# A change to a kernel

A Trainium2 kernel in raw Bass. Each change is traced through the code before it is run; then its result is given, and at the end why.

## The inputs

From the reference program:

~~~python
kernel_name = 'mk_vit_tower_d2_tok_img256_r4_578780'
~~~

The reference program's inputs, by name, type and shape:

~~~text
x: float32 [4, 1, 1024, 64]
L0_tok_d_gamma_batched: float32 [1024, 1024]
L0_tok_Wq: float32 [64, 64]
L0_tok_bq: float32 [64]
L0_tok_Wk: float32 [64, 64]
L0_tok_bk: float32 [64]
L0_tok_Wv: float32 [64, 64]
L0_tok_bv: float32 [64]
L0_tok_Wo: float32 [64, 64]
L0_tok_bo: float32 [64]
L0_tok_prelu_a: float32 []
L0_attn_ln_gamma: float32 [64]
L0_attn_ln_beta: float32 [64]
L0_attn_Wq: float32 [64, 64]
L0_attn_bq: float32 [64]
L0_attn_Wk: float32 [64, 64]
L0_attn_bk: float32 [64]
L0_attn_Wv: float32 [64, 64]
L0_attn_bv: float32 [64]
L0_attn_Wpos: float32 [64, 64]
L0_attn_u_bias: float32 [4, 16]
L0_attn_v_bias: float32 [4, 16]
L0_attn_Wout: float32 [64, 64]
L0_attn_bout: float32 [64]
L0_ffn_ln1_w: float32 [64]
L0_ffn_ln2_w: float32 [64]
L0_ffn_wq: float32 [64, 64]
L0_ffn_wk: float32 [32, 64]
L0_ffn_wv: float32 [32, 64]
L0_ffn_wo: float32 [64, 64]
L0_ffn_router_w: float32 [8, 64]
L0_ffn_w1: float32 [8, 170, 64]
L0_ffn_w2: float32 [8, 64, 170]
L0_ffn_w3: float32 [8, 170, 64]
L1_attn_W: float32 [64, 64]
L1_attn_b: float32 [64]
L1_ffn_Wg: float32 [64, 8]
L1_ffn_bg: float32 [8]
L1_ffn_W1: float32 [8, 64, 256]
L1_ffn_b1: float32 [8, 256]
L1_ffn_W2: float32 [8, 256, 64]
L1_ffn_b2: float32 [8, 64]
~~~

## The kernel

This version passes the check below. Parts that the changes do not touch are left out, as marked.

~~~python
from contextlib import ExitStack
import numpy as np
import concourse.bass as bass
from concourse import mybir
from concourse.alu_op_type import AluOpType as ALU
F32 = mybir.dt.float32
F32R = mybir.dt.float32r
BF16 = mybir.dt.bfloat16
F16 = mybir.dt.float16
I32 = mybir.dt.int32
U32 = mybir.dt.uint32
ACT = mybir.ActivationFunctionType
X = mybir.AxisListType.X
P = 128
B, T, D = 4, 1024, 64
NC = T // P
HALF = 512
H, DH = 4, 16
E = 8
# ... lines 20 to 41 left out
PROJECTIONS = [("tok_q", 2 * D), ("tok_k", 2 * D), ("tok_v", D), ("tok_o", D), ("v", D), ("out", D), ("cosine_v", D),
               ("gelu_gate", E), ("causal_o", D), ("causal_v", 2 * DH), ("router", E), ("affine", 4)]
COLUMNS = [("identity", P), ("parts", 3), ("prelu", 1), ("b1", NG)]
# ... lines 45 to 71 left out
def build(nc, t, out):
    with ExitStack() as ctx:
        def sb(name, shape, dt=F32):
            return ctx.enter_context(nc.sbuf_tensor(name, shape, dt))
        sems = {}
        def sem(name):
            if name not in sems:
                sems[name] = ctx.enter_context(nc.semaphore(name))
            return sems[name]
        turn_cos, turn_sin = sb("turn_cos", [P, T]), sb("turn_sin", [P, T])
        columns = sb("columns_sb", [P, sum(w for _, w in COLUMNS)])
        view = parts_of(columns, COLUMNS)
        ident, parts, prelu, b1e = (view[n] for n in ("identity", "parts", "prelu", "b1"))
# ... lines 85 to 88 left out
        projections = sb("projections_sb", [D + 1, sum(w for _, w in PROJECTIONS)])
        view = parts_of(projections, PROJECTIONS)
        tok_w = {n: view["tok_" + n] for n in "qkvo"}
        wv_b, wout_b, w_d, wg_e = (view[n] for n in ("v", "out", "cosine_v", "gelu_gate"))
# ... lines 93 to 99 stand in the diff
        m_lo = region[0:D, LO].rearrange("p (w q n) -> p w q n", w=2, q=NQ)
        m_hi = region[:, HI][:, 0:2 * NQ * P].rearrange("p (w q n) -> p w q n", w=2, q=NQ)
        m_down = region[:, HI][:, 2 * NQ * P:3 * NQ * P].rearrange("p (q n) -> p q n", q=NQ)
        e_lo = region[0:D, 0:NG * P].rearrange("p (q n) -> p q n", q=NG)
# ... lines 104 to 107 left out
                (("m_lo", (D, 2 * NQ * P)), ("m_hi", (P, 3 * NQ * P)), ("e_lo", (D, NG * P)), ("e_hi", (P, 2 * NG * P)))}
        exponents = sb("exponents", [P, len(EXPONENTS), NC])
        lowest = sb("lowest", [P, NC, E])
        first_key = sb("first_key", [P, E])
# ... lines 112 to 118 stand in the diff
        area = sb("area", [P, 6 * T + 8])
        assert nc.sbuf_base == base + 4 * (6 * T + 8)
        def at(name, offset, shape, dt=F32R):
            return nc.alloc_sbuf_tensor_at(name, shape, dt, offset=base + 4 * offset)
# ... lines 123 to 134 left out
        stack_a = probsT[:].rearrange("p a b t -> p (a b t)")
# ... lines 136 to 138 left out
        vb16 = big[0:DH, at16:at16 + H]
        wpos = big[0:DH, at16 + H:at16 + H + H * 4 * D].rearrange("d (h m) -> d h m", h=H)
        pe_raw = big[:, 3072:3072 + 2 * T].rearrange("p (a t) -> p a t", a=2)
        at64 = 3072 + 2 * T
# ... lines 143 to 148 stand in the diff
        work = sb("work", [P, T])
        top8 = sb("top8", [P, NC, 8])
        cut = sb("cut", [P, 21, NC])
        repeat = sb("repeat", [1, 1], I32)
        nmax = sb("nmax", [P, 32])
        rsum = sb("rsum", [P, 32])
        h = sb("h", [P, NC, D])
        xc_at = -(-nc.sbuf_base // 32) * 32
        xc = sb("xc", [P, NC, D])
# ... lines 158 to 163 stand in the diff
        bases, roots = st[:, 4:6], st[:, 6:8]
        gl = sb("gl", [P, 5, NC, E])
        gates = sb("gates", [P, NC, E])
        gs = sb("gs", [P, 3, NC])
        S = [ctx.enter_context(nc.psum_tensor(f"scores{i}", [P, T], F32)) for i in range(2)]
        R = [ctx.enter_context(nc.psum_tensor(f"ring{i}", [P, HALF], F32)) for i in range(2)]
        C = [ctx.enter_context(nc.psum_tensor(f"context{i}", [P, HALF], F32)) for i in range(2)]
        def f(ap):
            return ap.bitcast(F32)
# ... lines 173 to 179 left out
        a_q_hi, a_q_lo, a_keys = (stack_a[:, k * T:(k + 1) * T] for k in range(3))
        rounded_wide = rounded[:].rearrange("p a t -> p (a t)")
        a_k_hi = rounded_wide
        c_stack = q2[:, 0, :], q2[:, 1, :], q2_late[:, 0, :]
        d_hi, d_lo, d_stack = q1[:, 0, 0:T], q1[:, 1, 0:T], q2_late[:, 1, :]
        x_stack = rounded[:].rearrange("p a t -> p (a t)")
# ... lines 186 to 190 left out
        raw_e_down = work[:]
        e_hi_made = big[:, 6 * T:6 * T + NG * P].bitcast(F32R)
        e_lo_made = stack_a[0:D, 0:NG * P]
# ... lines 194 to 198 left out
        below = [work[:], nc.alloc_sbuf_tensor_at("below", [P, T], F32, offset=rounded_at)[:]]
# ... lines 200 to 205 left out
        def half(j):
            return slice(j * HALF, (j + 1) * HALF)
# ... lines 208 to 213 left out
        with nc.Block() as block:
            zeroed, loaded, made = sem("zeroed"), sem("loaded"), sem("made")
            fills = [(f(v_pad[:]), 0.0)]
            fills += [(fm[D:D + 1, :], 1.0), (fm2[D:D + 1, :], 1.0)]
            fills += [(exponents[:, i], value) for i, value in enumerate(EXPONENTS)] + [(lowest[:], -3.0e38)]
            fills += [(first_key[:, e:e + 1], float(E - e)) for e in range(E)]
            @block.gpsimd
            def _(pool):
                for n, (where, value) in enumerate(fills):
# ... lines 223 to 237 left out
            def _(sp):
# ... lines 239 to 247 left out
                load(fm[0:D, :], t["xT"][0])
# ... lines 249 to 274 left out
            def _(dve):
                for i, (hi, src, lo) in enumerate(up_parts):
                    dve.wait_ge(sem("weights_hi"), i + 1)
                    nc.vector.tensor_tensor(lo, src[0:D, :], f(hi[0:D, :]), ALU.subtract).then_inc(sem("weights_lo"), 1)
                for i, (dst, src) in enumerate(down_parts):
                    hi, lo = both_halves(dst)
                    dve.wait_ge(sem("weights_hi"), i + 3)
                    nc.vector.tensor_tensor(lo, src.rearrange("p (q n) -> p q n", n=D), f(hi), ALU.subtract)\
# ... lines 283 to 285 left out
                def step(ins):
                    ins.then_inc(made, 1)
                    n[0] += 1
                    dve.wait_ge(made, n[0])
                bqv = wqT_b[:, :, D:D + 1].rearrange("d h o -> d (h o)")
                step(nc.vector.tensor_tensor(bqv, bqv, vb16, ALU.add))
                step(nc.vector.tensor_scalar(wqT_b[:], wqT_b[:], 0.125, None, ALU.mult))
                step(nc.vector.tensor_tensor(qk_raw[D:D + 1, 0, :], qk_raw[D:D + 1, 0, :], u_row[D:D + 1, :], ALU.add))
# ... lines 294 to 302 left out
                for k in range(3):
                    if k < 2:
                        src = wqk_raw[:, 0:D].rearrange("m (g t d) -> m t g d", g=2, t=2)[:, k]
                    else:
                        src = wqk_raw[:, D:D + 2 * DH].rearrange("m (g d) -> m g d", g=2)
                    src = src.rearrange("m g (o d) -> m g o d", o=1)
                    out_ = qk_c[:, k].rearrange("m x (g k d) -> m x g k d", g=2, k=DUP)
# ... lines 310 to 315 stand in the diff
                    step(nc.vector.tensor_copy(hi[:], pe_raw[:, i, :]))
                    for b in range(2):
                        step(nc.vector.tensor_tensor(low[0:D, b, :], pe_raw[0:D, i, :], f(hi[0:D, :]), ALU.subtract))
                for hh in range(H):
                    dve.wait_ge(sem("posw_ready"), hh + 1)
                    nc.vector.tensor_copy(posw[:, hh, :], R[hh % 2][0:D + 1, 0:4 * D]).then_inc(sem("posw_copied"), 1)
            @block.tensor
            def _(pe):
                pe.wait_ge(made, 2)
                for hh in range(H):
                    if hh >= 2:
                        pe.wait_ge(sem("posw_copied"), hh - 1)
                    nc.tensor.matmul(R[hh % 2][0:D + 1, 0:4 * D], wqT_b[:, hh, :], wpos[:, hh, :],
                                     start=True, stop=True).then_inc(sem("posw_ready"), 1)
        class Attend:
            def __init__(self, name, groups, causal=False, prep=False):
# ... lines 332 to 336 left out
                self.t_at = {s[1:]: i for i, s in enumerate(x for x in self.steps if x[0] == "T")}
                self.ring = [s for s in self.steps if s[0] in "TF"]
                self.slot = {s: k for k, s in enumerate(self.ring)}
                self.wide = [s for s in self.steps if s[0] in "SP"]
                self.turn = {s: k for k, s in enumerate(self.wide)}
# ... lines 342 to 345 left out
            def wait_slot(self, eng, k):
# ... lines 347 to 349 left out
                if kind == "T":
                    eng.wait_ge(self.s("lo"), self.t_at[(x, j)] + 1)
# ... lines 352 to 360 left out
            def bank(self, *step):
# ... lines 362 to 364 left out
            def tensor(self, pe, scores, values, fix=None, prepare=None, make_values=None, after_scores=None):
                for kind, x, j in self.steps:
                    if after_scores and (kind, x, j) == ("T", 0, 0):
                        after_scores()
                    if kind == "P":
                        self.wait_wide(pe, self.turn[(kind, x, j)])
                        prepare(x, j, self.bank(kind, x, j)).then_inc(self.s("prep"), 1)
                    elif kind == "S":
                        self.wait_wide(pe, self.turn[(kind, x, j)])
                        ins = scores(x)
                        if fix is None:
                            ins.then_inc(self.s("scores"), 1)
                    elif kind == "V":
                        make_values()
                    elif kind == "F":
                        self.wait_slot(pe, self.slot[(kind, x, j)])
                        fix(x, R[self.slot[(kind, x, j)] % 2]).then_inc(self.s("scores"), 1)
                    elif kind == "T":
# ... lines 383 to 386 left out
                        for a in range(w // P, 4):
                            ins = nc.tensor.transpose(R[k % 2][:, chunk(a)], probs[:, x % 2, a, chunk(j)], ident[:])
                        ins.then_inc(self.s("turned"), 1)
                    else:
# ... lines 391 to 395 left out
                        pe.wait_ge(self.s("hi"), m + 1)
                        nc.tensor.matmul(C[x % 2][:, w:HALF], values(x, j), probsT[:, 0, m % SPLIT, w:HALF],
                                         start=(x < 2 and j == 0), stop=False, skip_group_check=True)
                        pe.wait_ge(self.s("lo"), m + 1)
# ... lines 400 to 402 left out
            def take_hi(self, act, x, j):
# ... lines 404 to 407 left out
                nc.scalar.activation(probsT[:, 0, m % SPLIT, w:HALF], R[k % 2][:, w:HALF], ACT.Copy)\
                    .then_inc(self.s("hi"), 1)
            def take_lo(self, dve, x, j):
                m, k, w = self.t_at[(x, j)], self.slot[("T", x, j)], self.width(x, j)
                dve.wait_ge(self.s("hi"), m + 1)
                nc.vector.tensor_tensor(probsT[:, 1, m % SPLIT, w:HALF], R[k % 2][:, w:HALF],
                                        f(probsT[:, 0, m % SPLIT, w:HALF]), ALU.subtract).then_inc(self.s("lo"), 1)
            def n_products(self):
                return len(self.t_at)
        AB = Attend("B", 2 * H, prep=True)
# ... lines 418 to 420 left out
        with nc.Fori(0, B) as seq:
            with nc.Block() as block:
                @block.sync
                def _(sp):
# ... lines 425 to 445 left out
                    sp.dma_start(fm[0:D, :], t["xT"][bass.ds(seq + 1, 1)].rearrange("o d t -> (o d) t"))\
# ... lines 447 to 459 left out
                def _(pool):
                    def hidden_lo(name, rounds):
                        for n in range(rounds):
# ... lines 463 to 467 left out
                            nc.gpsimd.tensor_tensor(probsT[:, 1, n % SPLIT, :], hidden[:, n % 3, :],
                                                    f(probsT[:, 0, n % SPLIT, :]), ALU.subtract)\
                                .then_inc(sem(f"{name}_lo"), 1)
                    for n, (k, p) in enumerate(POWERS):
# ... lines 472 to 474 left out
                        if n == 0:
                            for i, pad in enumerate((f(q1[:, :, T:T + 1]), f(q2_late[0:D, :, T - 1:T]))):
# ... lines 477 to 479 left out
                        if n == 0:
                            turned = sem("B_prep_pool")
                            for hh in range(H):
# ... lines 483 to 486 left out
                                nc.gpsimd.tensor_tensor(work[:], cosb[:, 0, :], cosb[:, 1, :], ALU.add).then_inc(turned, 1)
                                pool.wait_ge(turned, 2 * hh + 1)
                                pool.wait_ge(sem("B_prep_act"), 3 * hh + 2)
                                nc.gpsimd.tensor_tensor(q1[D:P, hh % 2, 0:T], work[D:P, :], f(rounded_wide[D:P, :]), ALU.subtract)\
# ... lines 491 to 507 left out
                def _(pe):
                    mm = nc.tensor.matmul
                    def project(dst, w, src, k, done):
                        for j in range(2):
                            ins = mm(dst(j), w, src[0:k, half(j)], start=True, stop=True)
                        ins.then_inc(done, 1)
                    def by_token(dst, src, w, k, n, done):
# ... lines 515 to 520 stand in the diff
                        ins.then_inc(done, 1)
                    def normalise(x):
                        pe.wait_ge(sem(f"{x}_recip"), 1)
                        for i in range(NC):
                            ins = nc.tensor.transpose(S[0][0:D, chunk(i)], work[:, i * D:(i + 1) * D], ident[:])
                        ins.then_inc(sem(f"{x}_spread"), 1)
                    project(lambda j: S[0][:, half(j)], tok_w["q"][:], fm, D + 1, sem("A_q"))
                    project(lambda j: S[1][:, half(j)], tok_w["k"][:], fm, D + 1, sem("A_k"))
                    by_token(R[0], fm, tok_w["v"][:], D + 1, D, sem("A_v"))
                    pe.wait_ge(sem("A_q_hi"), 1)
                    pe.wait_ge(sem("A_split"), 2)
                    for s in range(NC + 1):
                        if s < NC:
                            if s >= 2:
                                pe.wait_ge(sem("A_gated"), s - 1)
                            for j in range(2):
                                mm(S[s % 2][:, half(j)], a_keys[:, chunk(s)], a_q_hi[:, half(j)],
                                   start=True, stop=False)
                                ins = mm(S[s % 2][:, half(j)], a_keys[:, chunk(s)], a_q_lo[:, half(j)],
                                         start=False, stop=True)
                            ins.then_inc(sem("A_scores"), 1)
                        if s >= 1:
# ... lines 543 to 545 left out
                            for j in range(2):
                                ins = mm(C[j][0:D, :], v_tok[:, s - 1, :], probs[:, 0, (s - 1) % 2, half(j)],
                                         start=(s == 1), stop=(s == NC))
                            ins.then_inc(sem("A_products"), 1)
                    pe.wait_ge(sem("A_mix_copied"), 2)
                    by_token(R[1], fm2, tok_w["o"][:], D + 1, D, sem("A_out"))
# ... lines 552 to 554 left out
                    def prepare_b(hh, k, bank):
                        w = posw[:, hh, k * P:(k + 1) * P] if k < 2 else qkw[:, hh].rearrange("m a n -> m (a n)")
                        for j in range(2):
                            ins = mm(bank[:, half(j)], w, fm[:, half(j)], start=True, stop=True)
                        return ins
                    def late_scores(dst, b, i, j0, j1):
                        mm(dst, q1[:, b, i * P + 1:(i + 1) * P + 1], k1_late[:, j0:j1], start=True, stop=False,
                           skip_group_check=True)
                        return mm(dst, q2_late[:, b, chunk(i)], k2_late[:, b, j0:j1], start=False, stop=True,
                                  skip_group_check=True)
                    def scores_b(n):
                        hh, i = n // NC, n % NC
                        b, bank = hh % 2, AB.bank("S", n, 0)
# ... lines 568 to 575 left out
                        for j0, j1 in ((0, min(edge, HALF)), (HALF, edge)):
                            if j1 > j0:
                                mm(bank[:, j0:j1], q1[:, b, chunk(i)], k1[:, j0:j1], start=True, stop=False,
                                   skip_group_check=True)
                                mm(bank[:, j0:j1], q2[:, b, chunk(i)], k2[:, b, j0:j1], start=False, stop=True,
                                   skip_group_check=True)
                        for j0, j1 in ((edge, HALF), (max(edge, HALF), T)):
                            if j1 > j0:
                                late_scores(bank[:, j0:j1], b, i, j0, j1)
                    def fix_b(n, bank):
                        hh, i = n // NC, n % NC
                        b, j1 = hh % 2, min((i + 1) * P + 2, T)
                        late_scores(bank[:, 0:j1 - i * P], b, i, i * P, j1)
                        return mm(bank[:, 256:256 + j1 - i * P], q2[D:P, b, chunk(i)], k2[D:P, b, i * P:j1],
                                  start=True, stop=True, skip_group_check=True)
                    AB.tensor(pe, scores_b, lambda x, j: v_pad[:, j, x // 2, :], fix_b, prepare_b,
                              lambda: by_token(C[0], fm, wv_b[:], D + 1, D, sem("B_v")))
                    normalise("B")
                    pe.wait_ge(sem("B_context"), 2)
# ... lines 595 to 610 stand in the diff
                        for j0, j1 in ((0, min(edge, HALF)), (HALF, edge)):
                            if j1 > j0:
                                mm(S[n % 2][:, j0:j1], c_stack[hh % 2][rows, chunk(i)], c_stack[2][rows, j0:j1],
# ... lines 614 to 620 stand in the diff
                    by_token(R[0], fm2, wo_c[:], D, D, sem("C_out"))
                    pe.wait_ge(sem("normalised"), 3)
                    turn(xn, sem("x_turned"))
                    pe.wait_ge(sem("M_fm"), 2)
                    by_token(R[0], fm, router[:], D, E, sem("M_logits"))
                    def spread_gates(name):
                        pe.wait_ge(sem(f"{name}_gates"), 1)
                        for c in range(NC):
                            ins = nc.tensor.transpose(C[c // 4][0:E, chunk(c % 4)], gates[:, c, :], ident[:])
                        ins.then_inc(sem(f"{name}_gates_turned"), 1)
                    def spread(name, n, q, j):
                        mm(R[n % 2][:], gate_rows[:, q, :], gate_stack[:, half(j)], start=True, stop=True)\
                            .then_inc(sem(f"{name}_spread_gate"), 1)
                    def down(name, m, per_half, weights):
                        j, q = m // per_half, m % per_half
                        pe.wait_ge(sem(f"{name}_lo"), m + 1)
                        mm(C[j][:], weights[:, q, :], probsT[:, 0, m % SPLIT, :], start=(q == 0), stop=False,
                           skip_group_check=True)
                        if name == "E" and q == 0:
# ... lines 640 to 648 stand in the diff
                            for c in range(4 * j, 4 * j + 4):
                                ins = nc.tensor.transpose(S[0][:, c * D:(c + 1) * D], context_sum[:, chunk(c)], ident[0:D, 0:D])
                        ins.then_inc(sem(f"{name}_by_token"), 1)
                    def gate_and_up(n):
                        if n >= 2:
                            pe.wait_ge(sem("M_hidden"), n - 1)
                        for w, done in enumerate((sem("M_gate"), sem("M_up"))):
                            up(S[n % 2][:, half(w)], m_lo[:, w, n % NQ, :], m_hi[:, w, n % NQ, :], n // NQ).then_inc(done, 1)
# ... lines 657 to 675 left out
                    turn(f_tok, sem("x_turned"))
                    pe.wait_ge(sem("D_fm"), 1)
                    by_token(R[0], fm, w_d[:], D + 1, D, sem("D_v"))
                    pe.wait_ge(sem("D_unit_x"), 2)
                    for c in range(NC):
                        ins = nc.tensor.transpose(S[0][:, chunk(c)], work[:, chunk(c)], ident[:])
                    ins.then_inc(sem("D_turned_unit"), 1)
                    pe.wait_ge(sem("D_unit_split"), 2)
                    pe.wait_ge(sem("D_unit_hi"), 1)
                    def every_row():
                        pe.wait_ge(sem("D_ok"), 1)
                        mm(S[0][0:1, 0:1], all_rows, exponents[:, 2, 0:1], start=True, stop=True)\
                            .then_inc(sem("D_all_ok"), 1)
                    def scores_d(n):
                        for j in range(2):
                            mm(S[n % 2][:, half(j)], d_stack[:, chunk(n)], d_hi[:, half(j)], start=True, stop=False)
                            ins = mm(S[n % 2][:, half(j)], d_stack[:, chunk(n)], d_lo[:, half(j)],
                                     start=False, stop=True)
                        return ins
                    AD.tensor(pe, scores_d, lambda x, j: v_d[:, j, :], after_scores=every_row)
                    pe.wait_ge(sem("D_context"), 2)
                    for c in range(NC):
                        ins = nc.tensor.transpose(S[0][:, c * D:(c + 1) * D], context_sum[:, chunk(c)], ident[0:D, 0:D])
                    ins.then_inc(sem("D_by_token"), 1)
                    pe.wait_ge(sem("normalised"), 5)
                    turn(f_tok, sem("x_turned"))
                    pe.wait_ge(sem("E_fm"), 2)
                    by_token(R[0], fm, wg_e[:], D + 1, E, sem("E_logits"))
                    def up_e(n):
                        if n >= 4:
                            pe.wait_ge(sem("E_activated"), n - 3)
                        up(S[n // 2 % 2][:, half(n % 2)], e_lo[:, n % NG, :], e_hi[:, n % NG, :], n // NG)\
# ... lines 708 to 726 left out
                def _(act):
                    fn = nc.scalar.activation
                    def copy(dst, src):
                        return fn(dst, src, ACT.Copy)
                    def softmax_of(att, width):
                        scored = []
                        def exponential():
                            if scored:
# ... lines 735 to 740 left out
                                fn(probs[:, g % 2, a, 0:w], att.bank("S", x, 0)[:, 0:w], ACT.Exp, bias=nmax[:, x:x + 1],
                                   accum_out=rsum[:, x:x + 1])\
                                    .then_inc(att.s("probs"), 1)
                        for kind, x, j in att.steps:
                            if kind == "S":
                                exponential()
                                if att is AB and x % NC == 4:
# ... lines 748 to 764 left out
                    copy(toks(v_tok[:]), R[0][:]).then_inc(sem("A_v_copied"), 1)
                    act.wait_ge(sem("A_products"), NC)
                    for j in range(2):
                        copy(fm2[0:D, half(j)], C[j][0:D, :]).then_inc(sem("A_mix_copied"), 1)
                    act.wait_ge(sem("x_turned"), 1)
                    fn(fm[0:D, :], S[0][0:D, :], ACT.Identity, bias=affine[:, 1:2], scale=affine[:, 0:1])\
                        .then_inc(sem("B_fm"), 1)
                    def values_hi(x, width, group):
                        for hh in range(H):
                            src = C[0][:, 0:NC * width].rearrange("p (c d) -> p c d", d=width)
# ... lines 775 to 778 left out
                    def round_turned():
                        if turned_due:
                            hh = turned_due.pop()
                            act.wait_ge(sem("B_prep_pool"), 2 * hh + 1)
                            copy(q1[0:D, hh % 2, 0:T], work[0:D, :]).then_inc(sem("B_prep_act"), 1)
                            if hh:
                                act.wait_ge(sem("B_prep_dve"), 4 * hh)
                            copy(rounded_wide[D:P, :], work[D:P, :]).then_inc(sem("B_prep_act"), 1)
                    def prepare_b(hh, k):
# ... lines 788 to 791 left out
                        elif k == 2:
                            act.wait_ge(sem("B_prep"), PREP * hh + k + 1)
                            act.wait_ge(sem("B_prep_pool"), 2 * hh + 2)
                            copy(rounded_wide, AB.bank("P", hh, k)[:]).then_inc(sem("B_prep_act"), 1)
                    softmax_of(AB, lambda n: T)
                    def context(x):
                        act.wait_ge(sem(f"{x}_products"), {"B": AB, "C": AC, "D": AD}[x].n_products())
                        for j in range(2):
# ... lines 800 to 810 stand in the diff
                    context("C")
                    act.wait_ge(sem("x_turned"), 3)
                    fn(fm[0:D, :], S[0][0:D, :], ACT.Identity, scale=affine[:, 3:4]).then_inc(sem("M_fm"), 1)
                    fn(x_stack[0:D, :], S[0][0:D, :], ACT.Identity, scale=affine[:, 3:4]).then_inc(sem("M_fm"), 1)
                    act.wait_ge(sem("M_shifted"), 1)
                    fn(gl[:, 1], gl[:, 1], ACT.Exp).then_inc(sem("M_exp"), 1)
                    def gates_hi(name):
                        act.wait_ge(sem(f"{name}_gates_turned"), 1)
                        act.wait_ge(sem(f"{name}_cleared"), 1)
                        for j in range(2):
                            copy(gate_stack[0:E, half(j)], C[j][0:E, :]).then_inc(sem(f"{name}_gates_hi"), 1)
# ... lines 822 to 826 left out
                    def experts_sum(name, per_half):
                        for j in range(2):
                            act.wait_ge(sem(f"{name}_down"), per_half * (j + 1))
                            copy(context_sum[:, half(j)], C[j][D:P, :]).then_inc(sem(f"{name}_sum_copied"), 1)
                    for n in range(2 * NQ + 1):
                        if n < 2 * NQ:
# ... lines 833 to 835 left out
                            fn(activated[:, n % 3, :], S[n % 2][:, half(0)], ACT.Silu).then_inc(sem("M_silu"), 1)
# ... lines 837 to 842 left out
                    copy(fm[0:D, :], S[0][0:D, :]).then_inc(sem("D_fm"), 1)
                    act.wait_ge(sem("D_v"), 1)
                    copy(v_d[:, :, 0:D], R[0][:].rearrange("p (c d) -> p c d", d=D)).then_inc(sem("D_v_hi"), 1)
                    act.wait_ge(sem("D_turned_unit"), 1)
                    copy(d_hi, S[0][:]).then_inc(sem("D_unit_hi"), 1)
                    for x in range(NC):
                        act.wait_ge(AD.s("scores"), x + 1)
                        fn(probs[:, x // 4, x % 4, :], S[x % 2][:], ACT.Copy, accum_out=sums[:, x:x + 1])\
# ... lines 851 to 855 left out
                    for k in range(COUNTS):
                        act.wait_ge(sem("D_threshold"), k + 1)
                        for x in range(BY_VECTOR, NC):
                            if k == 0 and x == BY_VECTOR:
                                act.wait_ge(sem("D_halved"), NC - BY_VECTOR)
                            fn(unread[:, 3 + x - BY_VECTOR, :], halved[x], ACT.Sign, bias=threshold[k % 2][:, x:x + 1],
                               scale=-1.0, accum_out=count[:, x:x + 1]).then_inc(sem("D_signs"), 1)
                    def sparse_exp(x):
                        act.wait_ge(AD.s("sparse"), x + 1)
                        row = probs[:, x // 4, x % 4, :]
                        fn(row, row, ACT.Exp, accum_out=rsum[:, x:x + 1]).then_inc(AD.s("probs"), 1)
# ... lines 867 to 875 left out
                    copy(fm[0:D, :], S[0][0:D, :]).then_inc(sem("E_fm"), 1)
                    copy(x_stack[0:D, :], S[0][0:D, :]).then_inc(sem("E_fm"), 1)
                    act.wait_ge(sem("E_shifted"), 1)
                    fn(gl[:, 1], gl[:, 1], ACT.Exp).then_inc(sem("E_exp"), 1)
                    for n in range(2 * NG + 1):
                        if n < 2 * NG:
# ... lines 882 to 884 left out
                            fn(activated[:, n % 3, :], S[n // 2 % 2][:, half(n % 2)], ACT.Gelu, bias=b1e[:, n % NG:n % NG + 1])\
                                .then_inc(sem("E_activated"), 1)
                        if n == 0:
                            act.wait_ge(sem("E_gates_turned"), 1)
                            for j in range(2):
                                copy(fm2[0:E, half(j)], C[j][0:E, :]).then_inc(sem("E_gates_copied"), 1)
# ... lines 891 to 895 left out
                def _(dve):
                    v = nc.vector
                    own, n_own = sem("dve_own"), [0]
                    def step(ins):
                        ins.then_inc(own, 1)
                        n_own[0] += 1
                        dve.wait_ge(own, n_own[0])
                    def before_step(ins):
                        ins.then_inc(own, 1)
# ... lines 905 to 923 left out
                        v.tensor_reduce(nmax[:, n:n + 1], att.bank("S", n, 0)[:, 0:width], X, ALU.max, negate=True)\
# ... lines 925 to 973 left out
                    def gates_lo(name):
                        for j in range(2):
                            dve.wait_ge(sem(f"{name}_gates_hi"), j + 1)
                            v.tensor_tensor(gate_stack[D // 2:D // 2 + E, half(j)], C[j][0:E, :],
                                            f(gate_stack[0:E, half(j)]), ALU.subtract).then_inc(sem(f"{name}_gates_lo"), 1)
# ... lines 979 to 981 left out
                    def experts_sum(name):
                        for j in range(2):
                            dve.wait_ge(sem(f"{name}_sum_copied"), j + 1)
                            v.tensor_tensor(context_sum[:, half(j)], C[j][0:D, :], context_sum[:, half(j)], ALU.add)\
                                .then_inc(sem(f"{name}_summed"), 1)
                        dve.wait_ge(sem(f"{name}_by_token"), 1)
                        return v.tensor_tensor(toks(h[:]), toks(h[:]), S[0][:, 0:HALF], ALU.add)
                    dve.wait_ge(sem("A_q_hi"), 1)
                    v.tensor_tensor(a_q_lo, S[0][:], f(a_q_hi), ALU.subtract).then_inc(sem("A_split"), 1)
                    dve.wait_ge(sem("A_k_hi"), 1)
                    v.scalar_tensor_tensor(a_keys, f(a_k_hi), parts[:, 0:1], S[1][:], ALU.mult, ALU.add)\
# ... lines 993 to 1000 left out
                    y = R[1][:]
                    step(v.tensor_scalar(toks(sq[:]), y, 0.0, prelu[:, 0:1], ALU.min, ALU.mult))
                    dve.wait_ge(sem("stored"), 16 * seq + 16)
                    step(v.scalar_tensor_tensor(toks(h[:]), y, 0.0, toks(sq[:]), ALU.max, ALU.add))
# ... lines 1005 to 1007 left out
                    def prepare_b(hh, k):
                        b, bank, done = hh % 2, AB.bank("P", hh, k), sem("B_prep_dve")
                        dve.wait_ge(sem("B_prep"), PREP * hh + k + 1)
                        if k < 2:
# ... lines 1012 to 1015 left out
                            v.tensor_tensor(cosb[:, k, :], bank[:], (turn_cos, turn_sin)[k][:], ALU.mult).then_inc(done, 1)
                        else:
                            dve.wait_ge(sem("B_prep_act"), 3 * hh + 3)
                            v.scalar_tensor_tensor(q2[D:P, b, :], f(rounded_wide[0:D, :]), parts[0:D, 1:2], bank[0:D, :],
                                                   ALU.mult, ALU.add).then_inc(done, 1)
                            v.scalar_tensor_tensor(k2[D:P, b, :], f(rounded_wide[D:P, :]), parts[D:P, 2:3], bank[D:P, :],
                                                   ALU.mult, ALU.add).then_inc(done, 1)
                    content_due = []
                    for kind, x, j in AB.steps:
# ... lines 1025 to 1031 left out
                        elif kind == "F":
                            i, k, bank = x % NC, AB.slot[("F", x, 0)], AB.bank("S", x, 0)
                            w = min(P + 1, T - i * P)
                            dve.wait_ge(AB.s("scores"), x + 1)
                            v.copy_predicated(bank[:, i * P:i * P + w], late_mask[:, 0:w], R[k % 2][:, 0:w])\
                                .then_inc(AB.s("fixed"), 1)
                            dve.wait_ge(AB.s("fixed"), 2 * x + 1)
                            v.copy_predicated(bank[:, i * P:i * P + w], next_mask[:, 0:w],
                                              R[k % 2][:, 256:256 + w]).then_inc(AB.s("fixed"), 1)
# ... lines 1041 to 1048 left out
                    step(v.tensor_tensor(toks(h[:]), R[0][:], toks(h[:]), ALU.add))
                    center(h[:])
                    step(root_base(0, 1e-5))
                    power(root_base(1, 1e-6 * 1e-5, 1.0 + 1e-6))
# ... lines 1053 to 1078 stand in the diff
                            dve.wait_ge(AC.s("scores"), x + 1)
                            row_max(AC, x, (x % NC + 1) * P)
                        elif kind == "T":
                            AC.take_lo(dve, x, j)
                    normalise("C")
                    dve.wait_ge(sem("C_out"), 1)
                    step(v.tensor_tensor(toks(f_tok[:]), R[0][:], toks(f_tok[:]), ALU.add))
                    squares_of(f_tok[:])
                    power(root_base(0, 1e-6))
                    scaled(xn[:], f_tok[:], roots[:, 0]).then_inc(sem("normalised"), 1)
                    x_lo("M")
                    dve.wait_ge(sem("M_logits"), 1)
                    v.tensor_copy(gl[:, 0], R[0][:, 0:NC * E].rearrange("p (c e) -> p c e", e=E))\
# ... lines 1092 to 1094 left out
                    v.tensor_tensor(gl[:, 1], gl[:, 0], e_bcast(gs[:, 0]), ALU.subtract).then_inc(sem("M_shifted"), 1)
                    dve.wait_ge(sem("M_exp"), 1)
                    step(v.tensor_reduce(gs[:, 0], gl[:, 1], X, ALU.add))
# ... lines 1098 to 1101 left out
                    step(v.tensor_reduce(gs[:, 0], gates[:], X, ALU.add))
                    step(v.tensor_scalar(gs[:, 0], gs[:, 0], 1e-9, None, ALU.add))
# ... lines 1104 to 1106 left out
                    for n in range(2 * NQ):
# ... lines 1108 to 1111 left out
                        v.tensor_tensor(gated[:, n % 3, :], activated[:, n % 3, :], R[n % 2][:], ALU.mult)\
# ... lines 1113 to 1116 left out
                        v.tensor_tensor(hidden[:, n % 3, :], gated[:, n % 3, :], S[n % 2][:, half(1)], ALU.mult)\
                            .then_inc(sem("M_hidden"), 1)
                    step(v.tensor_tensor(h[:], h[:], f_tok[:], ALU.add))
# ... lines 1120 to 1124 left out
                    scaled(f_tok[:], xc[:], roots[:, 0]).then_inc(sem("normalised"), 1)
# ... lines 1126 to 1128 left out
                    twice = work[:].rearrange("p (c r d) -> p c r d", c=NC, r=2)
# ... lines 1130 to 1132 left out
                    v.tensor_tensor(v_d[:, :, D:P], R[0][:].rearrange("p (c d) -> p c d", d=D), f(v_d[:, :, 0:D]),
                                    ALU.subtract).then_inc(sem("D_v_lo"), 1)
                    dve.wait_ge(sem("D_unit_hi"), 1)
                    v.tensor_tensor(d_lo, S[0][:], f(d_hi), ALU.subtract).then_inc(sem("D_unit_split"), 1)
                    v.scalar_tensor_tensor(d_stack, f(d_hi), parts[:, 0:1], S[0][:], ALU.mult, ALU.add)\
# ... lines 1138 to 1150 left out
                    step(v.scalar_tensor_tensor(above, squares, 1.0 / T, above, ALU.mult, ALU.subtract))
# ... lines 1152 to 1227 left out
                    with dve.If(dve.value_load(repeat[0:1, 0:1]) != 0):
                        taken = sem("D_taken")
                        for n in range(NC):
                            src = probs[:, n // 4, n % 4, :]
                            for k in range(TOPK // 8):
                                at = 2 * (TOPK // 8 * n + k)
                                v.max(top8[:, 0, :], src if k == 0 else work[:]).then_inc(taken, 1)
# ... lines 1235 to 1256 left out
                    scaled(f_tok[:], xc[:], roots[:, 0]).then_inc(sem("normalised"), 1)
# ... lines 1258 to 1263 left out
                    v.tensor_tensor(gl[:, 1], gl[:, 0], e_bcast(gs[:, 0]), ALU.subtract).then_inc(sem("E_shifted"), 1)
# ... lines 1265 to 1289 left out
def tables():
# ... lines 1291 to 1307 left out
    parts = -np.stack([np.arange(P) >= D, copy % 2 == 1, copy >= 2], axis=1).astype(np.float32)
# ... lines 1309 to 1369 left out
~~~

## The check

Each version is built for the chip and then run in the instruction-level simulator with its race detector on. The run must end, and the outputs must be finite and agree with the reference within bounds. A version can fail by a data race, a semaphore race, a deadlock, NaN or inf, wrong values, a read of memory that it has not written, or a refusal by the build. The simulator fills memory that was never written with NaN and refuses most reads of bytes that still belong to an earlier tile.

## Change 1, to the kernel above

~~~diff
--- before.py
+++ after.py
@@ -93,7 +93,7 @@
         wo_c, wv_c, router, affine = (view[n][0:D] for n in ("causal_o", "causal_v", "router", "affine"))
         posw = sb("posw", [D + 1, H, 4 * D])
         qkw = sb("qkw", [D + 1, H, 2, D])
-        qk_c = sb("qk_c", [D, 3, 2, P])
+        qk_hi, qk_lo = sb("qk_hi", [P, 3, 2, P], F32R), sb("qk_lo", [D, 3, 2, P], F32R)
         b2e = sb("b2e", [E, D])
         region = sb("region", [P, 2 * NQ * P + 3 * NQ * P], F32R)
         LO, HI = slice(0, 2 * NQ * P), slice(2 * NQ * P, 5 * NQ * P)
@@ -112,7 +112,6 @@
         fm = sb("fm", [D + 1, T])
         fm2 = sb("fm2", [D + 1, T])
         context_sum = sb("context_sum", [D, T])
-        v_tok = sb("v_tok", [P, NC, D])
         v_d = sb("v_d", [P, NC, P], F32R)
         v_pad = sb("v_pad", [P, NC, H, P], F32R)
         base = -(-nc.sbuf_base // 32) * 32
@@ -143,6 +142,7 @@
         u_row = big[0:D + 1, at64:at64 + D]
         qk_raw = big[0:D + 1, at64 + D:at64 + 3 * D].rearrange("m (a n) -> m a n", a=2)
         wqk_raw = big[0:D, at64 + 3 * D:at64 + 4 * D + 2 * DH]
+        qk_c = context_sum[:, 0:6 * P].rearrange("m (k x n) -> m k x n", k=3, x=2)
         activated, gated, hidden = (big[:, 3 * i * HALF:3 * (i + 1) * HALF].rearrange("p (b t) -> p b t", b=3)
                                     for i in range(3))
         cosb = sb("cosb", [P, 2, T])
@@ -158,6 +158,7 @@
         sq = sb("sq", [P, NC, D])
         assert nc.sbuf_base == xc_at + 4 * 2 * NC * D
         f_tok = sb("f_tok", [P, NC, D])
+        v_tok = f_tok
         xn = sq
         st = sb("st", [P, 8, NC])
         shift, total, unit = st[:, 0], st[:, 1], st[:, 2]
@@ -310,6 +311,9 @@
                     for x, d0, s0, w in ((0, 0, 0, DH), (1, 0, DH // 2, DH // 2), (1, DH // 2, 0, DH // 2)):
                         step(nc.vector.tensor_copy(out_[:, x, :, :, d0:d0 + w],
                                                    src[:, :, :, s0:s0 + w].to_broadcast([D, 2, DUP, w])))
+                step(nc.vector.tensor_copy(qk_hi[0:D], qk_c))
+                step(nc.vector.tensor_copy(qk_hi[D:P], f(qk_hi[0:D])))
+                step(nc.vector.tensor_tensor(qk_lo[:], qk_c, f(qk_hi[0:D]), ALU.subtract))
                 step(nc.vector.tensor_copy(ident_bf[:], ident[:]))
                 step(nc.vector.tensor_copy(region[D:P, 0:NQ * P], big[D:P, 0:NQ * P]))
                 for i, (hi, low) in enumerate(((k1, k2), (k1_late, k2_late))):
@@ -515,6 +519,9 @@
                         for c in range(NC):
                             ins = mm(dst[:, c * n:(c + 1) * n], src[0:k, chunk(c)], w, start=True, stop=True)
                         ins.then_inc(done, 1)
+                    def up(bank, lo, hi, j):
+                        mm(bank, hi, x_stack[:, half(j)], start=True, stop=False)
+                        return mm(bank, lo, x_stack[0:D, half(j)], start=False, stop=True)
                     def turn(src, done):
                         for c in range(NC):
                             ins = nc.tensor.transpose(S[0][0:D, chunk(c)], src[:, c, :], ident[:])
@@ -595,16 +602,21 @@
                     by_token(R[0], fm2, wout_b[:], D + 1, D, sem("B_out"))
                     pe.wait_ge(sem("normalised"), 2)
                     turn(xn, sem("x_turned"))
-                    pe.wait_ge(sem("C_fm"), 1)
-                    for k in range(3):
-                        if k == 2:
-                            pe.wait_ge(sem("C_rope"), 2)
-                        project(lambda j: (R[j][:] if k == 1 else S[0][:, half(j)]), qk_c[:, k, 0, :], fm, D,
-                                sem("C_proj"))
-                        project(lambda j: (C[j][:] if k == 1 else S[1][:, half(j)]), qk_c[:, k, 1, :], fm, D,
-                                sem("C_proj"))
-                    pe.wait_ge(sem("C_rope"), 8)
+                    def project_c(k, x, banks):
+                        for j in range(2):
+                            ins = up(banks[j], qk_lo[:, k, x, :], qk_hi[:, k, x, :], j)
+                        ins.then_inc(sem("C_proj"), 1)
+                    pe.wait_ge(sem("C_rope"), 1)
+                    project_c(1, 0, [R[j][:] for j in range(2)])
+                    project_c(1, 1, [C[j][:] for j in range(2)])
+                    pe.wait_ge(sem("C_fm"), 2)
+                    project_c(0, 0, [S[0][:, half(j)] for j in range(2)])
+                    project_c(0, 1, [S[1][:, half(j)] for j in range(2)])
+                    pe.wait_ge(sem("C_rope"), 5)
                     by_token(C[0], fm, wv_c[:], D, 2 * DH, sem("C_v"))
+                    for x in range(2):
+                        pe.wait_ge(sem("C_rope"), 7 + x)
+                        project_c(2, x, [S[x][:, half(j)] for j in range(2)])
                     def scores_c(n):
                         hh, i = n // NC, n % NC
                         rows, edge = slice(D * (hh // 2), D * (hh // 2) + D), (i + 1) * P
@@ -614,7 +626,7 @@
                                    start=True, stop=False, skip_group_check=True)
                         return mm(S[n % 2][:, chunk(i)], ident_bf[:], future[:], start=False, stop=True,
                                   skip_group_check=True)
-                    pe.wait_ge(sem("C_rope"), 14)
+                    pe.wait_ge(sem("C_rope"), 15)
                     AC.tensor(pe, scores_c, lambda x, j: v_pad[:, j, x // 2, :])
                     normalise("C")
                     pe.wait_ge(sem("C_context"), 2)
@@ -640,9 +652,6 @@
                             mm(C[j][0:D, :], b2e[:], fm2[0:E, half(j)], start=False, stop=False, skip_group_check=True)
                         mm(C[j][:], weights[:, q, :], probsT[:, 1, m % SPLIT, :], start=False,
                            stop=(q == per_half - 1), skip_group_check=True).then_inc(sem(f"{name}_down"), 1)
-                    def up(bank, lo, hi, j):
-                        mm(bank, hi, x_stack[:, half(j)], start=True, stop=False)
-                        return mm(bank, lo, x_stack[0:D, half(j)], start=False, stop=True)
                     def sum_by_token(name):
                         for j in range(2):
                             pe.wait_ge(sem(f"{name}_summed"), j + 1)
@@ -800,11 +809,14 @@
                             copy(context_sum[:, half(j)], C[j][D:P, :]).then_inc(sem(f"{x}_ctx_copied"), 1)
                     context("B")
                     act.wait_ge(sem("x_turned"), 2)
-                    fn(fm[0:D, :], S[0][0:D, :], ACT.Identity, scale=affine[:, 2:3]).then_inc(sem("C_fm"), 1)
-                    for k in range(3):
-                        act.wait_ge(sem("C_rope"), (3, 9, 13)[k])
+                    for dst in (x_stack, fm):
+                        if dst is fm:
+                            act.wait_ge(sem("C_rope"), 1)
+                        fn(dst[0:D, :], S[0][0:D, :], ACT.Identity, scale=affine[:, 2:3]).then_inc(sem("C_fm"), 1)
+                    for n, k in enumerate((1, 0, 2)):
+                        act.wait_ge(sem("C_rope"), (6, 10, 14)[n])
                         copy(stack_a[:, k * T:(k + 1) * T], work[:]).then_inc(sem("C_rounded"), 1)
-                        if k == 1:
+                        if k == 0:
                             act.wait_ge(sem("C_v"), 1)
                             values_hi("C", 2 * DH, lambda hh: hh // 2)
                     softmax_of(AC, lambda n: (n % NC + 1) * P)
@@ -1053,26 +1065,34 @@
                     scaled(xn[:], xc[:], roots[:, 1]).then_inc(sem("normalised"), 1)
                     step(scaled(f_tok[:], xc[:], roots[:, 0]))
                     a, b = cosb[:, 0, :], cosb[:, 1, :]
-                    rope, n_rope = sem("C_rope"), 0
+                    rope, n_rope = sem("C_rope"), [0]
+                    def rope_step(ins):
+                        ins.then_inc(rope, 1)
+                        n_rope[0] += 1
+                    dve.wait_ge(sem("C_fm"), 1)
+                    rope_step(v.scalar_tensor_tensor(x_stack[D:P, :], S[0][0:D, :], affine[:, 2:3], f(x_stack[0:D, :]),
+                                                     ALU.mult, ALU.subtract))
                     dve.wait_ge(sem("rope_loaded"), 32)
-                    for k in range(3):
-                        for dst, table, banks in ((a, turn_cos, R if k == 1 else S[0]), (b, turn_sin, C if k == 1 else S[1])):
-                            dve.wait_ge(sem("C_proj"), 2 * k + (1 if dst is a else 2))
-                            if dst is a and k:
-                                dve.wait_ge(rope, n_rope)
+                    def split_c(n, k):
+                        dve.wait_ge(sem("C_rounded"), n + 1)
+                        rope_step(v.scalar_tensor_tensor(c_stack[k], f(stack_a[:, k * T:(k + 1) * T]),
+                                                         parts[:, 2:3] if k == 2 else parts[:, 1:2], work[:], ALU.mult, ALU.add))
+                    order = (1, 0, 2)
+                    for n, k in enumerate(order):
+                        for x, (dst, table) in enumerate(((a, turn_cos), (b, turn_sin))):
+                            dve.wait_ge(sem("C_proj"), 2 * n + x + 1)
+                            if n and x == 0:
+                                dve.wait_ge(rope, n_rope[0])
                             if k == 1:
                                 for j in range(2):
-                                    v.tensor_tensor(dst[:, half(j)], banks[j][:], table[:, half(j)], ALU.mult)\
-                                        .then_inc(rope, 1)
+                                    rope_step(v.tensor_tensor(dst[:, half(j)], (R, C)[x][j][:], table[:, half(j)], ALU.mult))
                             else:
-                                v.tensor_tensor(dst, banks[:], table[:], ALU.mult).then_inc(rope, 1)
-                            n_rope += 2 if k == 1 else 1
-                        dve.wait_ge(rope, n_rope)
-                        v.tensor_tensor(work[:], a, b, ALU.add).then_inc(rope, 1)
-                        dve.wait_ge(sem("C_rounded"), k + 1)
-                        v.scalar_tensor_tensor(c_stack[k], f(stack_a[:, k * T:(k + 1) * T]), parts[:, 2 if k == 2 else 1:3 if k == 2 else 2],
-                                               work[:], ALU.mult, ALU.add).then_inc(rope, 1)
-                        n_rope += 2
+                                rope_step(v.tensor_tensor(dst, S[x][:], table[:], ALU.mult))
+                        if n:
+                            split_c(n - 1, order[n - 1])
+                        dve.wait_ge(rope, n_rope[0])
+                        rope_step(v.tensor_tensor(work[:], a, b, ALU.add))
+                    split_c(2, 2)
                     values_lo("C", 2 * DH, lambda hh: hh // 2)
                     for kind, x, j in AC.steps:
                         if kind == "S":
~~~

### Trace

1. Hunks in order.
 - `qk_c` gives way to `qk_hi` [P,3,2,P] and `qk_lo` [D,3,2,P], both F32R.
 - The tensor `v_tok` is dropped.
 - `qk_c` becomes a view of `context_sum[:, 0:6 * P]`.
 - `v_tok = f_tok`.
 - Setup DVE gains three `step`s that fill `qk_hi` and `qk_lo`.
 - `up` moves to an earlier place in the tensor block.
 - The PE projections of C go through `up` in the order k = 1, 0, 2, with new waits on `C_rope` and `C_fm`; the final wait becomes 15.
 - ACT writes `x_stack`, then `fm` (`C_fm` 1, 2), and its rounding waits become 6, 10, 14.
 - DVE adds the low half of `x_stack`, reorders the rope work and delays each split by one round.

2. Setup bytes. `qk_c` has 3·2·128 = 768 columns of `context_sum`'s 1024, on the same D partitions. Is every element written before `tensor_copy(qk_hi[0:D], qk_c)`? The loop over k = 0..2 writes x=0 with d 0..15, and x=1 with d 0..7 and 8..15, for all g and DUP. All 768 columns are covered, each write being a `step` that waits for completion. `qk_hi[D:P]` is then copied from `qk_hi[0:D]`, and `qk_lo` is `qk_c - qk_hi`. Both of its SBUF inputs start at partition 0, and the outputs are F32R, as the matmul operands need. Does anything else use `context_sum` in setup? The printed fills do not. In the loop it is first written at `context("B")`, after the setup block, and no printed line reads `qk_c` any more.

3. `made` gains three increments. The printed outside waiter, `pe.wait_ge(made, 2)`, refers to counts that precede the insertion, and DVE's own count comes from `n[0]`. It closes.

4. `v_tok = f_tok`: same shape [P,NC,D], F32. ACT writes it in A with `copy(toks(v_tok[:]), R[0][:])`, and PE reads it through `A_products`. The first printed `f_tok` write in the loop is `scaled(f_tok[:], xc[:], roots[:, 0])` at the end of B, after PE has passed all A products. Can the previous sequence's readers of `f_tok` still be running? Each trip has its own `nc.Block`, and semaphores such as `A_q` are awaited at 1 on every trip, so trips must be separated. The store is guarded at the write of `h`, by `stored`, which indicates `h` as its source. The lines that end E are left out.

5. `C_rope` by hand. Low half of x: 1. n=0 (k=1): four multiplies give 2 to 5, the add 6. n=1 (k=0): multiplies 7 and 8, `split_c(0,1)` 9, add 10. n=2 (k=2): multiplies 11 and 12, `split_c(1,0)` 13, add 14. `split_c(2,2)`: 15. ACT waits (6, 10, 14) match the adds; PE's 5, 7, 8 and 15 match the last R/C read, the S[0] read, the S[1] read and the last split. All increments come from DVE, so no other producer can satisfy a wait. The last table read remains count 12, as in the old order, so a left-out wait at 12 or later for reloading the tables would still be sound.

6. `C_proj`: (1,0) 1, (1,1) 2, (0,0) 3, (0,1) 4, (2,0) 5, (2,1) 6. DVE waits `2 * n + x + 1`: 1, 2, then 3, 4, then 5, 6. They match in the new order.

7. Is S[0] read by ACT and DVE at once? The Trainium skill's PSUM page says even two engines' reads of one bank and quadrant collide. ACT reads S[0] into `x_stack` (`C_fm` 1). DVE waits for `C_fm` 1, reads S[0] and raises `C_rope` to 1. ACT waits for `C_rope` 1 before its second read. PE writes S[0] only after `C_fm` 2, which follows both. The three uses are serial.

8. Other banks. k=1 writes R and C after `C_rope` 1; R[0]'s B output was read by DVE before `normalised` 2, and C's B context was consumed before `B_context`. `by_token(C[0], ...)` waits for 5, after all four multiplies. k=2 overwrites S[0] after 7 and S[1] after 8. ACT's `values_hi` reads C[0] only after `C_v`. No bank has two owners.

9. `x_stack` is `rounded`. Could AB still read it when ACT writes? Pool's subtraction reads `rounded_wide[D:P]`; ACT itself waits for `B_prep_pool` at `2 * hh + 2` in the k=2 preparation. DVE's reads precede `normalised` 2, which PE awaits before raising `x_turned`, and ACT awaits that. DVE's write to partitions 64..127 follows `C_fm` 1. The next overwrite, for M, follows `x_turned` 3, after PE has finished C.
 `q2`, `q2_late` and `stack_a` coexist with `rounded` as live data in B or A, so the early split into `c_stack[1]` leaves the x data for k=2 intact.

10. Operands of the low half: S[0][0:D] is the only PSUM tensor input; `affine[:, 2:3]` and `x_stack[0:D]` start at partition 0. The output moves to D:P, the same shift as the existing `q2[D:P]` write from `bank[0:D]`. Values: hi·x_hi + hi·x_lo from K=128 with both halves of `qk_hi` equal, then lo·x_hi from K=64. Only lo·lo is lost. Each bank has `start=True` then `stop=True` back to back.

11. `work`, `a`, `b`. At n=1 the multiply into `a` waits for rope 6, so the first add has read both. The second add waits for rope 9; `split_c(0,1)` had already waited for `C_rounded` 1, so both ACT's and DVE's reads of `work` are over. At n=2 the waits are 10 and 13, with `C_rounded` 2. `split_c(2,2)` waits for `C_rounded` 3, which follows the add at 14.

12. Is there a cycle? ACT at 6 needs only k=1; DVE at n=1 needs `C_proj` 3 and 4, for which PE needs `C_fm` 2, already reached. `split_c(0,1)` needs ACT's first copy, which waits for 6. PE at 7 needs DVE's first multiply of n=1, which needs nothing later. ACT's `values_hi` needs `C_v`, issued before PE's wait for 7. No cycle appears.

13. Space: +3072 − 2048 = 1024 bytes net per partition. The total cannot be formed from the printed lines, and the growth is small.

14. Weighing: no fault was met. The riskiest new access is ACT's and DVE's alternating reads of S[0], closed by `act.wait_ge(sem("C_rope"), 1)`. What remains is left-out users of `f_tok` or of the space. The forecast is a pass.

Verdict before the run: it passes the check (chance of passing: 87 in 100).

### Result

The version passed the check.

## Why change 1 passed

A near version failed with a data race:

~~~text
PsumBankConflict: PSUM bank conflict (core 0): DVE READ(scores0) and the earlier Activation READ(scores0) both use PSUM bank 0, partitions 0-31, and nothing orders them: the earlier instruction is Activation instruction #131 and engine DVE is only synchronized with Activation instructions through #130.
Prior Instruction I-3326 : ACT Activation out=[dt.float32@fm_set:[[1024, 64], [1, 1024]]] in=[dt.float32@scores0_set:[[1024, 64], [1, 1024]], 0, dt.float32@projections_sb_set+690:[[692, 64], [1, 1]], 0] func=ActivationFunctionType.Identity  update:S[C_fm]++1
[cut]
~~~

From that version to this one:

~~~diff
--- before.py
+++ after.py
@@ -811,4 +811,6 @@
                     act.wait_ge(sem("x_turned"), 2)
                     for dst in (x_stack, fm):
+                        if dst is fm:
+                            act.wait_ge(sem("C_rope"), 1)
                         fn(dst[0:D, :], S[0][0:D, :], ACT.Identity, scale=affine[:, 2:3]).then_inc(sem("C_fm"), 1)
                     for n, k in enumerate((1, 0, 2)):
~~~

The easiest break is the shared read of `S[0][0:D, :]`. ACT reads it twice, into `x_stack` and into `fm`, and DVE reads it once in between to make `x_stack[D:P, :]`. DVE starts after `dve.wait_ge(sem("C_fm"), 1)`, which ACT's first read raises. Its result is the first `rope_step`, so it sets `C_rope` to 1. The kept line, `act.wait_ge(sem("C_rope"), 1)` under `if dst is fm`, holds ACT's second read until then.

The near version lacks only that wait. Its message names ACT `I-3326`, which writes `fm` from `scores0` and updates `C_fm`, against a DVE read of `scores0`. It reports bank 0, partitions 0-31, with DVE synchronised through ACT #130 but not #131. #130 is likely the `x_stack` read; the DVE instruction is not printed, and is likely the new `scalar_tensor_tensor`.

The rule comes from the message and from the Trainium skill's PSUM page: two different engines on one bank and quadrant at once collide, reads against reads included. PE is held separately: it waits for `C_rope` 1 and `C_fm` 2 before writing S[0].

The reordered counts also agree: adds at 6, 10 and 14, splits at 9, 13 and 15, and S[0] and S[1] freed at 7 and 8.

The trace in hindsight. The forecast was right, and step 7 decided it: it named the ACT and DVE reads of S[0] and stated ACT's wait for `C_rope` 1, which the near version lacks. Recounted: `C_rope` ends at 15, `C_proj` at 6, and space grows by 1024 bytes (two 3072-byte tensors replace one of 3072 and `v_tok`'s 2048). Step 4 infers separation between trips and the source of `stored` partly from left-out lines; step 8 on `B_context` and step 9 on what shares memory with `stack_a` and `q2` also lean on them. The pass settles these doubts for the simulator only; a chip run was not run.

To carry over. When a change makes a second engine read a PSUM bank that another engine reads more than once, check that each of those reads is ordered with the newcomer, since two reads of one bank and quadrant also conflict.
